# Hybrid block: state recurrences, attention, two-direction scan and masked routed operations

A Trainium2 kernel in raw Bass, and a series of changes to it. Each change is traced through the code, then its result is given.

The activations stay in `X`, 128 partitions by 1024 columns: four groups of 32 channels, each group holding four batch items of 256 tokens. One `nc.Block` gives each engine that it uses its own program, and semaphores such as `s["bank filled"]`, `s["state"]` and `s["normalised"]` order the engines over SBUF buffers and the eight banks of `ps`. The two recurrences run through `recur_tensor`: `bank_fill` puts 32 steps of inputs into a bank, each step adds a state matmul, the scalar engine writes the next state, and `bank_out` projects a finished bank that `add_bank_out` adds to `X`. Normalisations, softmax attention, a two-direction scan with decays and the routed attention or feed-forward operations reuse the same banks in sequence.

## The kernel

This version passes the check below. Parts that the changes do not touch are left out, as marked.

~~~python
from contextlib import ExitStack
import numpy as np
import concourse.bass as bass
from concourse import mybir
ALU = mybir.AluOpType
ACT = mybir.ActivationFunctionType
F32 = mybir.dt.float32
BF16 = mybir.dt.bfloat16
U32 = mybir.dt.uint32
I32 = mybir.dt.int32
AX = mybir.AxisListType.X
P = 128
B, C, T = 16, 32, 256
G = P // C
J = B // G
N = J * T
HALF = N // 2
TT = T // P
HEADS = 4
HD = C // HEADS
E2 = 2 * C
NS = 16
PH = E2 // HEADS
K = 4
NB, NOPS, HID = 33, 19, 128
ARENA = 29696
STATES = B * (T + 1)
BANKS = 8
STEP_BANK = HALF // B
assert BANKS * STEP_BANK == T
UNITS = 3 * B
STEPS = (4, 3, 3)
assert np.prod(STEPS) >= NB
EPS = 1e-5
MASKED = -1e30
ROWS = 2 * G * HEADS
WEIGHTS = [
    ("ident", P), ("centre", P), ("avg_by_group", G), ("block", P), ("eps", 1), ("one", 1),
    ("L0_W_in", P), ("L0_BmT", P), ("L0_AT", P), ("L0_Cm", P), ("L0_W_outT", P),
    ("L0_D", 1), ("L0_b_in", 1), ("L0_W_inT", E2), ("L0_beta", 1), ("L0_gamma", 1), ("L0_b_out", 1),
    ("L1_w1T", P), ("L1_w2T", P), ("L1_waT", P),
    ("L1_b1", 1), ("L1_b2", 1), ("L1_ba", 1), ("L1_a1", 1), ("L1_a2", 1), ("L1_aa", 1),
    ("neg_ident", P), ("ones32", C), ("group_mask", G),
    ("L2_wqT", P), ("L2_wkT", P), ("L2_wvT", P),
    ("L2_A_q", P), ("L2_A_k", P), ("L2_A_v", P), ("L2_B_qT", P), ("L2_B_kT", P), ("L2_B_vT", P),
    ("cos", T), ("sin", T), ("head_mask", G * HEADS), ("L2_wo_by_head", C),
# ... lines 47 to 53 left out
COL = {}
NW = 0
# ... lines 56 to 58 left out
CONSTS = [("identb", P), ("zeros", P), ("mask_above", P), ("mask_below", P), ("zeros2", P)]
CCOL = {}
NC = 0
# ... lines 62 to 64 left out
def hybrid_block(nc, x, weights, consts, w1, b1, w2, b2, wq, wk, wv, wo, attn_mask, ffn_mask, out):
    with ExitStack() as ctx:
        def sb(name, shape, dt=F32):
            return ctx.enter_context(nc.sbuf_tensor(name, shape, dt))
        class Signals(dict):
            def __missing__(self, what):
                self[what] = ctx.enter_context(nc.semaphore("s_" + what.replace(" ", "_")))
                return self[what]
        s = Signals()
        class Chain:
            def __init__(self, eng, sem):
                self.eng, self.sem, self.n = eng, sem, 0
            def __call__(self, ins):
                self.n += 1
                ins.then_inc(self.sem, 1)
                self.eng.wait_ge(self.sem, self.n)
        ps = ctx.enter_context(nc.psum_tensor("ps", [P, 8, HALF], F32))
        wsb = sb("wsb", [P, NW])
        csb = sb("csb", [P, NC], BF16)
        def W(name, rows=P):
            at, w = COL[name]
            return wsb[0:rows, at:at + w]
        def CB(name, rows=P):
            at, w = CCOL[name]
            return csb[0:rows, at:at + w]
        def CB_pair(first, second):
            assert CCOL[first][0] + CCOL[first][1] == CCOL[second][0]
            return csb[:, CCOL[first][0]:CCOL[second][0] + CCOL[second][1]]
        def banks(a, b):
            return ps[:, a:b, :].rearrange("p a b -> p (a b)")
        X = sb("X", [P, N])
# ... lines 96 to 118 left out
            def __init__(self):
                self.at = 0
# ... lines 121 to 170 left out
        Xj = X[:].rearrange("p (j t) -> p j t", j=J)
        def halves(t):
            return [t[:, h * HALF:(h + 1) * HALF] for h in range(2)]
        def norm_tensor(pe, n):
            for h in range(2):
                pe.wait_ge(s["X ready"], n + 1)
                nc.tensor.matmul(ps[:, h, :], W("centre"), halves(X)[h], start=True, stop=True).then_inc(s["centred"], 1)
            for h in range(2):
                pe.wait_ge(s["squares"], 2 * n + h + 1)
                for jt in range(h * 4, h * 4 + 4):
                    mm = nc.tensor.matmul(ps[:, 6 + h, jt * G:(jt + 1) * G], sq[:, jt * P:(jt + 1) * P], W("avg_by_group"),
                                          start=True, stop=True)
                mm.then_inc(s["variance"], 1)
            for h in range(2):
                pe.wait_ge(s["1/sigma"], 2 * n + h + 1)
                for jt in range(h * 4, h * 4 + 4):
                    mm = nc.tensor.matmul(ps[:, 2 + h, (jt % 4) * P:(jt % 4 + 1) * P],
                                          sq[:, jt * P:(jt + 1) * P], W("ident"),
                                          start=True, stop=True)
                mm.then_inc(s["1/sigma rows"], 1)
        def norm_vector(dve, n):
            for h in range(2):
                dve.wait_ge(s["squares"], 2 * n + h + 1)
                nc.vector.tensor_copy(halves(xc)[h], ps[:, h, :]).then_inc(s["centred copy"], 1)
            for h in range(2):
                dve.wait_ge(s["sigma"], 2 * n + h + 1)
                cols = sigma[:, h * 4 * G:(h + 1) * 4 * G]
                nc.vector.reciprocal(cols, cols).then_inc(s["1/sigma by token"], 1)
                dve.wait_ge(s["1/sigma by token"], 2 * n + h + 1)
                nc.vector.tensor_copy(halves(sq)[h].rearrange("p (a c) -> p a c", c=C),
                                      cols.unsqueeze(2).to_broadcast([P, 4 * G, C])).then_inc(s["1/sigma"], 1)
            for h in range(2):
                dve.wait_ge(s["1/sigma rows"], 2 * n + h + 1)
                dve.wait_ge(s["centred copy"], 2 * n + h + 1)
                nc.vector.tensor_tensor(halves(xn)[h], halves(xc)[h], ps[:, 2 + h, :], ALU.mult).then_inc(s["normalised"], 1)
        def norm_scalar(act, n):
            act.preload_act_table(ACT.Sqrt)
            for h in range(2):
                act.wait_ge(s["centred"], 2 * n + h + 1)
                nc.scalar.activation(halves(sq)[h], ps[:, h, :], ACT.Square).then_inc(s["squares"], 1)
            for h in range(2):
                act.wait_ge(s["variance"], 2 * n + h + 1)
                cols = slice(h * 4 * G, (h + 1) * 4 * G)
                nc.scalar.activation(sigma[:, cols], ps[:, 6 + h, cols], ACT.Sqrt, bias=W("eps")).then_inc(s["sigma"], 1)
        xnj = xn[:].rearrange("p (j t) -> p j t", j=J)
        def fills(n, k, g):
            return G * (BANKS * n + k) + g
        def bank_fill(pe, n, k, g, rows, w_in):
            group = slice(C * g, C * (g + 1))
            if g > 0:
                pe.wait_ge(s["bank filled"], fills(n, k, g))
            nc.tensor.matmul(ps[0:rows, k, g * P:(g + 1) * P], w_in[group, C * g:C * g + rows],
                             xnj[group, :, STEP_BANK * k:STEP_BANK * (k + 1)], start=(g == 0), stop=True, skip_group_check=True)\
                .then_inc(s["bank filled"], 1)
        def bank_out(k, g, rows, w_out):
            mm = nc.tensor.matmul(ps[C * g:C * g + C, k, 0:P], w_out, states[0:rows, g, :, STEP_BANK * k + 1:STEP_BANK * (k + 1) + 1],
                                  start=True, stop=True)
            if g == G - 1:
                mm.then_inc(s["bank out"], 1)
        def step_columns(k, rows, t):
            return ps[0:rows, k, :].rearrange("p (b t) -> p b t", t=STEP_BANK)[:, :, t]
        def recur_tensor(pe, n, rows, w_in, w_state, w_out):
            for t in range(T):
                k, r = t // STEP_BANK, t % STEP_BANK
                if r == 0 and n == 0:
                    pe.wait_ge(s["bank biased"], k + 1)
                if r == 0 and n == 1:
                    pe.wait_ge(s["bank filled"], fills(n, k, G))
                if t > 0:
                    pe.wait_ge(s["state"], n * T + t)
                nc.tensor.matmul(step_columns(k, rows, r), w_state, states[0:rows, :, :, t].rearrange("p g j -> p (g j)"),
                                 start=False, stop=True, skip_group_check=True).then_inc(s["pre-state"], 1)
                if k > 0 and r in (4, 7, 10, 13):
                    bank_out(k - 1, (r - 4) // 3, rows, w_out)
                if k < BANKS - 1 and r in (17, 20, 23, 26):
                    if n == 0 and k + 1 == 6 and r == 17:
                        pe.wait_ge(s["L0 skip added"], 2)
                    if n == 1 and STEP_BANK * (k + 1) == P and r == 17:
                        pe.wait_ge(s["F input"], 2)
                    bank_fill(pe, n, k + 1, (r - 17) // 3, rows, w_in)
            pe.wait_ge(s["state"], (n + 1) * T)
            for g in range(G):
                bank_out(BANKS - 1, g, rows, w_out)
        def recur_scalar(act, n, rows, func):
            for t in range(T):
                act.wait_ge(s["pre-state"], n * T + t + 1)
                nc.scalar.activation(states[0:rows, :, :, t + 1].rearrange("p g j -> p (g j)"),
                                     step_columns(t // STEP_BANK, rows, t % STEP_BANK), func).then_inc(s["state"], 1)
        def add_bank_out(dve, n, k):
            dve.wait_ge(s["bank out"], BANKS * n + k + 1)
            cols = Xj[:, :, STEP_BANK * k:STEP_BANK * (k + 1)]
            return nc.vector.tensor_tensor(cols, cols, ps[:, k, 0:P].rearrange("p (j t) -> p j t", j=J), ALU.add)
        def gate(dve, link, d, j):
            dve.wait_ge(s["M products"], 3 * B * d + 12 * (j + 1))
            link(nc.vector.scalar_tensor_tensor(yg[:, j, :], xf[:, j, :], W(("fwd", "bwd")[d] + "_D"), ps[:, 6 + j % 2, :],
                                                ALU.mult, ALU.add))
            dve.wait_ge(s["M z"], 4 * (d + 1))
            nc.vector.tensor_tensor(yg[:, j, :], yg[:, j, :], zf[:, j, :], ALU.mult).then_inc(s["M y"], 1)
        def decay_part(link, d, part):
            rows, dst = cs[ROWS * d:ROWS * (d + 1), :, :], c3[ROWS * part:ROWS * (part + 1), :, :]
            link(nc.vector.tensor_copy(dst, rows))
            if part < 2:
                link(nc.vector.tensor_tensor(rows, rows, dst, ALU.subtract))
        def decay_operand(d, k):
            sums = c3[:, :, 1 - d:1 - d + T]
            if k < G:
                return nc.vector.tensor_scalar(key_side[d][k // 2][:, k % 2, :].rearrange("p (j t) -> p j t", j=J), sums,
                                               W("key_rows")[:, k:k + 1], W("query_ones")[:, k:k + 1], ALU.mult, ALU.add)
            h = k - G
            return nc.vector.tensor_scalar(query_side[d][:, h, :].rearrange("p (j t) -> p j t", j=J), sums,
                                           W("query_rows")[:, h:h + 1], W("key_minus_ones")[:, h:h + 1], ALU.mult, ALU.add)
# ... lines 282 to 333 left out
        M_BLOCKS = (((0, 0), (0, 1), (1, 1)), ((0, 0), (1, 0), (1, 1)))
        block = ctx.enter_context(nc.Block())
        @block.sync
        def _(sp):
            sp.dma_start(Xj, xr).then_inc(s["x loaded"], 16)
            l0 = COL["L1_w1T"][0]
            sp.dma_start(wsb[:, 0:l0], weights[:, 0:l0]).then_inc(s["L0 weights loaded"], 16)
            sp.dma_start(wsb[:, l0:], weights[:, l0:]).then_inc(s["weights loaded"], 16)
            sp.dma_start(csb[:], consts).then_inc(s["consts loaded"], 16)
            sp.dma_start(masks[:, 0, :], attn_mask.rearrange("(a n) o -> a (n o)", a=1)).then_inc(s["masks loaded"], 16)
            sp.dma_start(masks[:, 1, :], ffn_mask.rearrange("(a n) o -> a (n o)", a=1)).then_inc(s["masks loaded"], 16)
            sp.wait_ge(s["M weights"], 1)
            sp.wait_ge(s["normalised"], 8)
# ... lines 347 to 351 left out
            def attention(i, op, n):
                for m, w in enumerate((wq, wk, wv, wo)):
                    sp.dma_start(w4[:, m, :], w[bass.ds(i, 1), bass.ds(op, 1), :, :].rearrange("a b c d -> (a b) c d")
                                 .to_broadcast([G, C, C])).then_inc(s["R attention weights"], 16)
            def feed_forward(i, op, n, step):
                at = (bass.ds(i, 1), bass.ds(op, 1))
                sp.dma_start(w1s, w1[at[0], at[1], :, :].rearrange("a b c d -> (a b) c d").to_broadcast([G, C, HID]))\
                    .then_inc(s["R first weights"], 16)
                sp.wait_ge(s["R ffn written"], n * 2)
                sp.dma_start(b1s, b1[at[0], at[1], :].rearrange("a b (c d) -> (a b c) d", d=1)).then_inc(s["R ffn weights"], 16)
                sp.dma_start(w2s, w2[at[0], at[1], :, :].rearrange("a b c d -> (a b c) d")).then_inc(s["R ffn weights"], 16)
                sp.dma_start(b2s, b2[at[0], at[1], :].rearrange("a b (c d) -> (a b) c d", d=1).to_broadcast([G, C, 1]))\
                    .then_inc(s["R ffn weights"], 16)
# ... lines 365 to 369 left out
        def _(pe):
            pe.wait_ge(s["L0 weights loaded"], 16)
            nc.tensor.matmul(ps[:, 4, 0:P], W("L0_W_in", E2), W("L0_BmT", E2), start=True, stop=True)
            nc.tensor.matmul(ps[:, 4, P:2 * P], W("L0_Cm", E2), W("L0_W_outT", E2), start=True, stop=True)
            nc.tensor.matmul(ps[0:E2, 5, 0:1], W("L0_W_inT", C), W("L0_beta", C), start=True, stop=True).then_inc(s["L0 folds"], 1)
            pe.wait_ge(s["L0 z bias"], 1)
            nc.tensor.matmul(ps[:, 4, 2 * P:3 * P], W("L0_W_in", E2), d_wout[:], start=True, stop=True)
            nc.tensor.matmul(ps[:, 5, 2:3], W("L0_BmT", E2), z_b[:], start=True, stop=True)
            nc.tensor.matmul(ps[:, 5, 1:2], d_wout[:], z_b[:], start=True, stop=True).then_inc(s["L0 folds"], 1)
            norm_tensor(pe, 0)
            pe.wait_ge(s["L0 weights"], 1)
            pe.wait_ge(s["normalised"], 2)
            for g in range(G):
                bank_fill(pe, 0, 0, g, NS, u_w[:])
            for h in range(2):
                nc.tensor.matmul(ps[:, 6 + h, :], g2[:], halves(xn)[h], start=True, stop=True).then_inc(s["L0 skip"], 1)
            recur_tensor(pe, 0, NS, u_w[:], W("L0_AT", NS)[:, 0:NS], g1[0:NS, 0:C])
            pe.wait_ge(s["weights loaded"], 16)
            for i, w in enumerate("qkv"):
                mm = nc.tensor.matmul(ps[:, 0, i * P:(i + 1) * P], W("L2_A_" + w, HD), W(f"L2_B_{w}T", HD), start=True, stop=True)
            mm.then_inc(s["lora products"], 1)
            pe.wait_ge(s["gn done"], 1)
            for i, w in enumerate(("L1_w2T", "L1_w1T", "L1_waT")):
                for h in range(2):
                    nc.tensor.matmul(ps[:, 2 * i + h, :], W(w), halves(xn)[h], start=True, stop=True).then_inc(s["L1 proj"], 1)
            queries = pm[:, 1, :].rearrange("p (j t) -> p j t", j=J)
            pe.wait_ge(s["L1 prelu"], 2)
# ... lines 397 to 445 left out
            mm.then_inc(s["L2 proj"], 1)
            pe.wait_ge(s["consts loaded"], 16)
            pe.wait_ge(s["L2 values by token"], 1)
            pe.wait_ge(s["L2 rotated"], 2)
            q = qk[:, 0, :].rearrange("p (j t) -> p j t", j=J)
            for u in range(UNITS + 5):
                if u < UNITS:
                    b, part = u // 3, u % 3
                    j, g = b // G, b % G
                    if b < G and part == 0:
                        pe.wait_ge(s["L2 keys"] if g % 2 else s["L2 keys scalar"], g // 2 + 1)
                    if u >= 3:
                        pe.wait_ge(s["L2 exp"], u - 2)
# ... lines 459 to 481 left out
                if u >= 5 and (u - 5) % 3 == 0 and (u - 5) // 3 < B:
# ... lines 483 to 485 left out
                    if b >= 2:
                        pe.wait_ge(s["L2 added"], b - 1)
                    for qt, kt in ((0, 0), (1, 0), (1, 1)):
                        for h in range(HEADS):
# ... lines 490 to 494 left out
                if u >= 7 and (u - 7) % 3 == 0:
                    b = (u - 7) // 3
                    pe.wait_ge(s["L2 attended"], b + 1)
                    nc.tensor.matmul(ps[C * (b % G):C * (b % G) + C, 6 + b % 2, T:2 * T], W("L2_wo_by_head"),
                                     oat[:, (b % G) * T:(b % G + 1) * T], start=True, stop=True).then_inc(s["L2 out"], 1)
            norm_tensor(pe, 2)
            pe.wait_ge(s["normalised"], 6)
            for h in range(2):
                nc.tensor.matmul(ps[:, 4 + h, :], W("F_WT"), halves(xn)[h], start=True, stop=True).then_inc(s["F proj"], 1)
            pe.wait_ge(s["F row stats"], 1)
            nc.tensor.matmul(ps[:, 6, 0:2], W("avg_g"), fst[:, 0:2], start=True, stop=True).then_inc(s["F stats"], 1)
            pe.wait_ge(s["F input"], 1)
            for g in range(G):
                bank_fill(pe, 1, 0, g, C, W("ident"))
            recur_tensor(pe, 1, C, W("ident"), W("F_VT", C)[:, 0:C], W("ident", C)[:, 0:C])
            norm_tensor(pe, 3)
            pe.wait_ge(s["normalised"], 8)
            for h in range(2):
                mm = nc.tensor.matmul(ps[0:2 * ROWS, 4 + h, :], W("M_dtW"), halves(xn)[h], start=True, stop=True)
            mm.then_inc(s["M dt proj"], 1)
            def project_x(d):
                off = (K - 1) * d
                for gp in range(2):
                    for h in range(2):
                        for gl in range(2):
                            mm = nc.tensor.matmul(ps[E2 * gl:E2 * (gl + 1), 2 * gp + h, :], wx[:, d, :],
                                                  xs[:, 2 * h:2 * h + 2, 2 * gp + gl, off:off + T], start=True, stop=True)
                        mm.then_inc(s["M x proj"], 1)
            def project_z(d):
                for gp in range(2):
                    for h in range(2):
                        nc.tensor.matmul(ps[:, 2 * gp + h, :], W(("fwd", "bwd")[d] + "_z")[:, gp * P:(gp + 1) * P], halves(xn)[h],
                                         start=True, stop=True).then_inc(s["M z proj"], 1)
            def project_out(d):
                pe.wait_ge(s["M squares"], J * (d + 1))
                for bank, lhs, rhs, done in ((4, W("avg_e"), zf, s["M mean squares"]), (6, wout[:, d, :], yg, s["M out"])):
                    for h in range(2):
                        for gp in range(2):
                            mm = nc.tensor.matmul(ps[2 * C * gp:2 * C * (gp + 1), bank + h, :], lhs,
                                                  rhs[:, 2 * h:2 * h + 2, gp * T:(gp + 1) * T], start=True, stop=True)
                        mm.then_inc(done, 1)
# ... lines 536 to 545 left out
            for d in range(2):
# ... lines 547 to 559 left out
                for i in range(2):
                    if d == 1:
                        pe.wait_ge(s["M mean squares saved"] if i == 0 else s["M out saved"], 2 if i == 0 else 1)
                    elif i == 1:
                        pe.wait_ge(s["M dt by token"], 1)
# ... lines 565 to 578 left out
                for n in range(3 * B + 2):
                    if n < 3 * B:
# ... lines 581 to 585 left out
                        if n % 3 == 0:
# ... lines 587 to 590 left out
                            for i, (sk, tq) in enumerate(blocks):
                                mm = nc.tensor.matmul(ps[:, 4 + b % 2, i * P:(i + 1) * P], bz[:, g, j, sk * P:(sk + 1) * P],
                                                      cpj[:, j, tq * P:(tq + 1) * P], start=(i == 0), stop=(i == 2))
                            mm.then_inc(s["M CB"], 1)
                        diag = st_ == tt_
                        if diag:
# ... lines 597 to 680 left out
            def feed_forward(i, op, n, step):
                for k in range(2 * G):
                    if k >= 4:
                        done = s["R relu scalar"] if k % 2 == 0 else s["R relu vector"]
                        pe.wait_ge(done, n * 4 + (k - 4) // 2 + 1)
                    if k < G:
                        pe.wait_ge(s["R first weights spread"], n * G + (k + 1))
                    nc.tensor.matmul(ps[:, k % 4, :], w1z[:, k % G, :], halves(xn)[k // G], start=True, stop=True)\
                        .then_inc(s["R hidden"], 1)
                    if k in (5, 7):
                        h = (k - 5) // 2
                        pe.wait_ge(s["R ffn weights"], n * 48 + 48)
                        for name in ("R relu scalar", "R relu vector"):
                            pe.wait_ge(s[name], n * 4 + (2 * h + 2))
                        for g in range(G):
                            nc.tensor.matmul(ps[C * g:C * g + C, 4 + h, :], w2s, hidden[:, G * h + g, :], start=True, stop=True)\
                                .then_inc(s["R ffn out"], 1)
            routed("tensor", pe, attention, feed_forward)
        @block.scalar
        def _(act):
            norm_scalar(act, 0)
            act.preload_act_table(ACT.Tanh)
            recur_scalar(act, 0, NS, ACT.Tanh)
            act.wait_ge(s["gn stats"], 1)
            nc.scalar.activation(rstd[:], mv[:, :, 1], ACT.Sqrt, bias=W("eps")).then_inc(s["gn sigma"], 1)
            for i, bias in enumerate(("L1_b2", "L1_b1", "L1_ba")):
                act.wait_ge(s["L1 proj"], 2 * i + 2)
                nc.scalar.activation(pr[:, i, :], ps[:, 2 * i:2 * i + 2, :].rearrange("p a b -> p (a b)"), ACT.Identity,
                                     bias=W(bias)).then_inc(s["L1 biased"], 1)
            act.preload_act_table(ACT.Exp)
            for b in range(B + 2):
                if b < B:
                    act.wait_ge(s["L1 minus max"], b + 1)
                    if b >= 3:
                        act.wait_ge(s["L1 turned"], b - 2)
                    for qt in range(TT):
                        ins = nc.scalar.activation(by_query1[:, b % 3, qt * T:(qt + 1) * T], ps[:, b % 3, qt * T:(qt + 1) * T], ACT.Exp,
                                                   bias=softmax1[:, b % 3, 1, qt:qt + 1], accum_out=softmax1[:, b % 3, 2, qt:qt + 1])
                    ins.then_inc(s["L1 exp"], 1)
                if b == 1:
# ... lines 721 to 730 left out
            def keys_scalar(g):
                for h in range(HEADS):
                    gh = g * HEADS + h
                    ins = nc.scalar.activation(kz[:, gh, :, :].rearrange("p j t -> p (j t)"), qk[:, 1, :], ACT.Copy,
                                               scale=W("head_mask")[:, gh:gh + 1])
                ins.then_inc(s["L2 keys scalar"], 1)
# ... lines 737 to 740 left out
            for u in range(UNITS + 2):
                if u == 1:
                    keys_scalar(2)
                if u < UNITS:
# ... lines 745 to 748 left out
                    for h in range(heads):
                        ins = nc.scalar.activation(by_query[:, u % 3, h * width:(h + 1) * width],
                                                   ps[:, u % 3, h * width:(h + 1) * width], ACT.Exp,
                                                   bias=softmax[:, u % 3, 1, h:h + 1], scale=HD ** -0.5,
                                                   accum_out=softmax[:, u % 3, 2, h:h + 1])
                    ins.then_inc(s["L2 exp"], 1)
                if u >= 2:
                    v = u - 2
                    act.wait_ge(s["L2 turned"], v + 1)
                    if v >= 6:
                        act.wait_ge(s["L2 pv"], v // 3 - 1)
                    nc.scalar.activation(prob6[:, v % 6, :], ps[:, 3 + v % 3, :], ACT.Copy).then_inc(s["L2 turned saved"], 1)
            norm_scalar(act, 2)
            act.wait_ge(s["F variance"], 1)
            nc.scalar.activation(fst[:, 3:4], fst[:, 3:4], ACT.Sqrt, bias=W("eps")).then_inc(s["F sigma"], 1)
            act.preload_act_table(ACT.Sigmoid)
            recur_scalar(act, 1, C, ACT.Sigmoid)
            norm_scalar(act, 3)
            rows = 2 * ROWS
            act.wait_ge(s["M dt steps"], 1)
            nc.scalar.activation(drow[0:rows, 1, :], drow[0:rows, 1, :], ACT.Exp).then_inc(s["M dt exp"], 1)
            nc.scalar.activation(fst[0:rows, 4:5], W("M_A_log", rows), ACT.Exp).then_inc(s["M dt exp"], 1)
            act.wait_ge(s["M dt exp"], 1)
            nc.scalar.activation(drow[0:rows, 1, :], drow[0:rows, 1, :], ACT.Ln, bias=W("one", rows)).then_inc(s["M dt log"], 1)
            act.preload_act_table(ACT.Silu)
            def gates(d):
                for k in range(4):
                    gp, h = k // 2, k % 2
                    act.wait_ge(s["M z proj"], 4 * d + k + 1)
                    nc.scalar.activation(zf[:, 2 * h:2 * h + 2, gp * T:(gp + 1) * T],
                                         ps[:, k, :].rearrange("p (j t) -> p j t", j=2), ACT.Silu).then_inc(s["M z"], 1)
            def sigmas(d):
                for h in range(2):
                    act.wait_ge(s["M mean squares"], 2 * d + h + 1)
                    nc.scalar.activation(halves(oat)[h], halves(oat)[h] if d == 0 else ps[:, 4 + h, :], ACT.Sqrt, bias=W("eps"))\
                        .then_inc(s["M sigma"], 1)
            def squares(d, j):
                act.wait_ge(s["M y"], J * d + j + 1)
                nc.scalar.activation(zf[:, j, :], yg[:, j, :], ACT.Square).then_inc(s["M squares"], 1)
            gates(0)
            for d in range(2):
                name = ("fwd", "bwd")[d]
                if d == 1:
                    act.wait_ge(s["M y"], J)
                for k in range(4):
# ... lines 794 to 801 left out
                if d == 1:
                    for h in range(2):
                        act.wait_ge(s["M mean squares"], h + 1)
                        nc.scalar.activation(halves(oat)[h], ps[:, 4 + h, :], ACT.Copy).then_inc(s["M mean squares saved"], 1)
                act.wait_ge(s["M bc"], 2 * d + 1)
                nc.scalar.activation(bp, banks(4, 6), ACT.Silu, bias=W(name + "_bB")).then_inc(s["M B"], 1)
                act.wait_ge(s["M bc"], 2 * d + 2)
                nc.scalar.activation(cp, banks(6, 8), ACT.Silu, bias=W(name + "_bC")).then_inc(s["M C"], 1)
                if d == 1:
                    gates(1)
                act.preload_act_table(ACT.Exp)
                for n in range(3 * B):
                    count = 3 * B * d + n
                    act.wait_ge(s["M exponent"], count + 1)
                    if count >= 3:
                        act.wait_ge(s["M gram"], count - 2)
                    nc.scalar.activation(decay[:, n % 3, :], ps[:, n % 4, :], ACT.Exp).then_inc(s["M decay"], 1)
                    if n % 12 == 6 and n > 12:
                        squares(d, n // 12 - 1)
                    if d == 1 and n == 2:
                        act.wait_ge(s["M mean squares saved"], 2)
                        sigmas(0)
                        act.preload_act_table(ACT.Exp)
                squares(d, J - 1)
                act.preload_act_table(ACT.Silu if d == 0 else ACT.Sqrt)
            act.wait_ge(s["M forward added"], 1)
            sigmas(1)
            norm_scalar(act, 4)
            def attention(i, op, n):
                for m, dst in enumerate((rq[:, 0, :], rq[:, 1, :], oat[:])):
                    act.wait_ge(s["R proj"], n * 3 + (m + 1))
                    nc.scalar.activation(dst, banks(2 * m, 2 * m + 2), ACT.Copy).then_inc(s["R copied"], 1)
                act.wait_ge(s["R values turned"], n + 1)
                nc.scalar.activation(vt[:].rearrange("p a b -> p (a b)"), banks(6, 8), ACT.Copy).then_inc(s["R values by token"], 1)
                for b in range(B):
                    act.wait_ge(s["R scores T"], n * B + (b + 1))
                    if b >= 2:
                        act.wait_ge(s["R pv"], n * B + (b - 1))
                    nc.scalar.activation(prob[:, b % 2, 0:HALF], ps[:, b % 4, :], ACT.Exp, scale=C ** -0.5).then_inc(s["R exp"], 1)
            def feed_forward(i, op, n, step):
                act.preload_act_table(ACT.Relu)
                act.wait_ge(s["R ffn weights"], n * 48 + 48)
                for k in range(0, 2 * G, 2):
                    act.wait_ge(s["R hidden"], n * 8 + (k + 1))
                    nc.scalar.activation(hidden[:, k, :], ps[:, k % 4, :], ACT.Relu, bias=b1s).then_inc(s["R relu scalar"], 1)
            routed("scalar", act, attention, feed_forward)
        @block.vector
        def _(dve):
            link = Chain(dve, s["vector step"])
            dve.wait_ge(s["x loaded"], 16)
            nc.vector.memset(states[:, :, :, 0:1], 0.0).then_inc(s["X ready"], 1)
            dve.wait_ge(s["L0 weights loaded"], 16)
            nc.vector.tensor_scalar(d_wout[:], W("L0_W_outT", E2), W("L0_D", E2), None, ALU.mult).then_inc(s["L0 d_wout"], 1)
            dve.wait_ge(s["L0 folds"], 1)
            nc.vector.tensor_tensor(z_b[:], W("L0_b_in", E2), ps[0:E2, 5, 0:1], ALU.add).then_inc(s["L0 d_wout"], 1)
            dve.wait_ge(s["L0 d_wout"], 2)
            nc.vector.scalar_tensor_tensor(u_w[:], ps[:, 4, 0:P], W("L0_gamma"), W("block"), ALU.mult, ALU.mult)
            nc.vector.tensor_tensor(g1[:], W("block"), ps[:, 4, P:2 * P], ALU.mult).then_inc(s["L0 z bias"], 1)
            dve.wait_ge(s["L0 folds"], 2)
            nc.vector.scalar_tensor_tensor(g2[:], ps[:, 4, 2 * P:3 * P], W("L0_gamma"), W("block"), ALU.mult, ALU.mult)
            nc.vector.tensor_copy(u_b[:], ps[:, 5, 2:3])
            nc.vector.tensor_tensor(o_b[:], W("L0_b_out"), ps[:, 5, 1:2], ALU.add).then_inc(s["L0 weights"], 1)
            norm_vector(dve, 0)
            def bias_bank(k):
                dve.wait_ge(s["bank filled"], fills(0, k, G))
                nc.vector.tensor_scalar(ps[0:NS, k, :], ps[0:NS, k, :], u_b[0:NS], None, ALU.add).then_inc(s["bank biased"], 1)
            bias_bank(0)
            for h in range(2):
                dve.wait_ge(s["L0 skip"], h + 1)
                nc.vector.scalar_tensor_tensor(halves(X)[h], ps[:, 6 + h, :], o_b[:], halves(X)[h], ALU.add, ALU.add)\
                    .then_inc(s["L0 skip added"], 1)
            dve.wait_ge(s["L0 skip added"], 2)
            bias_bank(1)
            dve.wait_ge(s["masks loaded"], 32)
            either = flags.rearrange("p n o -> p (n o)")[:, 0:NB * NOPS]
            link(nc.vector.tensor_tensor(acting[:, 0:NB * NOPS], masks[:, 0, :], masks[:, 1, :], ALU.max))
# ... lines 878 to 896 left out
            nc.vector.tensor_copy(lora[:].rearrange("p a b -> p (a b)"), ps[:, 0, 0:3 * P])
            dve.wait_ge(s["gn sigma"], 1)
            link(nc.vector.reciprocal(rstd[:], rstd[:]))
            for j in range(J):
# ... lines 901 to 913 left out
            def prelu(i, slope):
                dve.wait_ge(s["L1 biased"], i + 1)
                link(nc.vector.tensor_scalar(pm[:, i, :], pr[:, i, :], 0.0, W(slope), ALU.min, ALU.mult))
                nc.vector.scalar_tensor_tensor(pm[:, i, :], pr[:, i, :], 0.0, pm[:, i, :], ALU.max, ALU.add)\
                    .then_inc(s["L1 prelu"], 1)
# ... lines 919 to 955 left out
            def keys_vector(g):
                for h in range(HEADS):
                    gh = g * HEADS + h
                    ins = nc.vector.tensor_scalar(kz[:, gh, :, :].rearrange("p j t -> p (j t)"), qk[:, 1, :],
                                                  W("head_mask")[:, gh:gh + 1], None, ALU.mult)
                ins.then_inc(s["L2 keys"], 1)
            for u in range(UNITS + 6):
# ... lines 963 to 982 left out
                if u >= 6 and (u - 6) % 3 == 0 and (u - 6) // 3 < B:
                    b = (u - 6) // 3
                    dve.wait_ge(s["L2 pv"], b + 1)
                    if b >= G:
                        dve.wait_ge(s["L2 out"], b - G + 1)
                    nc.vector.tensor_copy(oat[:, (b % G) * T:(b % G + 1) * T], ps[:, 6 + b % 2, 0:T]).then_inc(s["L2 attended"], 1)
                if u >= 8 and (u - 8) % 3 == 0:
                    b = (u - 8) // 3
                    dve.wait_ge(s["L2 out"], b + 1)
                    rows = X[C * (b % G):C * (b % G) + C, (b // G) * T:(b // G + 1) * T]
                    ins = nc.vector.tensor_tensor(rows, rows, ps[C * (b % G):C * (b % G) + C, 6 + b % 2, T:2 * T], ALU.add)
                    ins.then_inc(s["L2 added"] if b < B - 1 else s["X ready"], 1)
            norm_vector(dve, 2)
            for h in range(2):
# ... lines 997 to 1004 left out
            link(nc.vector.tensor_tensor(fst[:, 4:5], fst[:, 2:3], fst[:, 2:3], ALU.mult))
            nc.vector.tensor_tensor(fst[:, 3:4], fst[:, 3:4], fst[:, 4:5], ALU.subtract).then_inc(s["F variance"], 1)
            dve.wait_ge(s["F sigma"], 1)
            link(nc.vector.reciprocal(fst[:, 3:4], fst[:, 3:4]))
            link(nc.vector.tensor_tensor(fst[:, 5:6], fst[:, 3:4], W("F_gamma"), ALU.mult))
            link(nc.vector.tensor_tensor(fst[:, 6:7], fst[:, 2:3], fst[:, 5:6], ALU.mult))
            link(nc.vector.tensor_tensor(fst[:, 6:7], W("F_beta"), fst[:, 6:7], ALU.subtract))
            for tc in range(TT):
                cols = slice(tc * P, (tc + 1) * P)
                nc.vector.tensor_scalar(xn[:].rearrange("p (j t) -> p j t", j=J)[:, :, cols],
                                        banks(4, 6).rearrange("p (j t) -> p j t", j=J)[:, :, cols], fst[:, 5:6], fst[:, 6:7],
                                        ALU.mult, ALU.add).then_inc(s["F input"], 1)
            nc.vector.memset(wbc.rearrange("p a b c -> p (a b c)"), 0.0)
            nc.vector.memset(xs[:, :, :, 0:K - 1], 0.0)
# ... lines 1019 to 1035 left out
            nc.vector.scalar_tensor_tensor(drow[0:rows, 1, :], drow[0:rows, 0, :], -1.0, drow[0:rows, 0, :], ALU.mult, ALU.min)\
                .then_inc(s["M dt steps"], 1)
            dve.wait_ge(s["M dt log"], 1)
            nc.vector.scalar_tensor_tensor(drow[0:rows, 3, :], drow[0:rows, 0, :], 0.0, drow[0:rows, 1, :], ALU.max, ALU.add)\
                .then_inc(s["M dt"], 1)
# ... lines 1041 to 1055 left out
            for d, name in enumerate(("fwd", "bwd")):
# ... lines 1057 to 1070 left out
                def split_b(g):
                    nc.vector.tensor_scalar(bz[:, g, :, :].rearrange("p j t -> p (j t)"), bp, W("group_mask")[:, g:g + 1],
                                            None, ALU.mult).then_inc(s["M B split"], 1)
# ... lines 1074 to 1079 left out
                for n in range(3 * B):
                    b, count = n // 3, 3 * B * d + n
                    dve.wait_ge(s["M CB"], B * d + b + 1)
                    dve.wait_ge(s["M decay"], count + 1)
                    if count >= 3:
# ... lines 1085 to 1101 left out
                    if d == 1 and n % 12 == 8:
                        dve.wait_ge(s["M sigma"], 2)
                        cols = slice((n // 12) * T, (n // 12 + 1) * T)
                        link(nc.vector.reciprocal(oat[:, cols], oat[:, cols]))
                        link(nc.vector.tensor_tensor(projected[:, cols], projected[:, cols], oat[:, cols], ALU.mult))
                        ins = nc.vector.tensor_tensor(X[:, cols], X[:, cols], projected[:, cols], ALU.add)
                        if n == 44:
                            ins.then_inc(s["M forward added"], 1)
                gate(dve, link, d, J - 1)
            for h in range(2):
                dve.wait_ge(s["M sigma"], 2 + h + 1)
                link(nc.vector.reciprocal(halves(oat)[h], halves(oat)[h]))
                dve.wait_ge(s["M out"], 2 + h + 1)
# ... lines 1115 to 1162 left out
            def feed_forward(i, op, n, step):
                dve.wait_ge(s["R first weights"], n * 16 + 16)
                for g in range(G):
                    nc.vector.tensor_scalar(w1z[:, g, :], w1s, W("group_mask")[:, g:g + 1], None, ALU.mult)\
                        .then_inc(s["R first weights spread"], 1)
                dve.wait_ge(s["R ffn weights"], n * 48 + 48)
                def out_half(h):
                    dve.wait_ge(s["R ffn out"], n * 8 + 4 * (h + 1))
                    nc.vector.tensor_scalar(halves(xn)[h], ps[:, 4 + h, :], b2s, None, ALU.add).then_inc(s["R ffn written"], 1)
                for k in range(1, 2 * G, 2):
                    if k == 2 * G - 1:
                        out_half(0)
                        dve.wait_ge(s["R ffn written"], n * 2 + 1)
                        pick(step)
                    dve.wait_ge(s["R hidden"], n * 8 + (k + 1))
                    nc.vector.tensor_scalar(hidden[:, k, :], ps[:, k % 4, :], b1s, 0.0, ALU.add, ALU.max)\
                        .then_inc(s["R relu vector"], 1)
                out_half(1)
                dve.wait_ge(s["R ffn written"], n * 2 + 2)
# ... lines 1182 to 1184 left out
def _grouped(w):
    out = np.zeros((P, P), np.float32)
    for g in range(G):
        out[C * g:C * g + w.shape[0], C * g:C * g + w.shape[1]] = w
    return out
def _slots(v):
    out = np.zeros(v.shape[:-1] + (G, C), np.float32)
    out[..., :, :v.shape[-1]] = v[..., None, :]
    return out.reshape(v.shape[:-1] + (P,))
def _pack(a):
    w = np.zeros((P, NW), np.float32)
    def put(name, v):
        at, width = COL[name]
        v = np.asarray(v, np.float32)
        if v.ndim == 1:
            v = v[:, None]
        assert v.shape[1] == width, (name, v.shape)
        w[:v.shape[0], at:at + width] = v
# ... lines 1203 to 1208 left out
    put("avg_g", np.tile(np.eye(C), (G, G)) / G)
# ... lines 1210 to 1218 left out
    put("L0_W_in", np.tile(a["L0_conv_W_in"], (1, G)))
# ... lines 1220 to 1222 left out
    put("L0_W_outT", np.tile(a["L0_conv_W_out"].T, (1, G)))
# ... lines 1224 to 1227 left out
    put("L0_gamma", np.tile(a["L0_conv_gamma"], G))
    put("L0_b_out", np.tile(a["L0_conv_b_out"], G))
# ... lines 1230 to 1238 left out
    for n in "qkv":
        put(f"L2_A_{n}", np.tile(a["L2_attn_lora_A_" + n], (1, G)))
        put(f"L2_B_{n}T", np.tile(a["L2_attn_lora_B_" + n].T, (1, G)))
    freq = (1.0 / np.float32(10000.0) ** (np.arange(0, HD, 2, dtype=np.float32) / HD)).astype(np.float32)
    angle = np.arange(T, dtype=np.float32)[:, None] * freq[None, :]
    put("cos", np.tile(np.repeat(np.cos(angle), 2, axis=1).T, (P // HD, 1)))
    put("sin", np.tile(np.repeat(np.sin(angle), 2, axis=1).T, (P // HD, 1)))
    put("F_WT", _grouped(a["L2_ffn_W"].T))
    put("F_VT", _grouped(a["L2_ffn_V"].T))
    put("F_gamma", np.tile(a["L2_ffn_gamma"], G))
    put("F_beta", np.tile(a["L2_ffn_beta"], G))
    dtw, dtb, alog = (np.zeros(n + (2, 2, G, HEADS), np.float32) for n in ((P,), (), ()))
    for d, name in enumerate(("fwd", "bwd")):
        m = {k: a[f"L3_attn_{name}_{k}"] for k in ("in_proj", "conv_w", "conv_b", "A_log", "dt_bias", "D", "norm_w", "out_proj")}
        taps = m["conv_w"].T if d == 0 else m["conv_w"].T[::-1]
        put(name + "_proj", np.tile(m["in_proj"][:, E2:2 * E2 + 2 * NS], (K, 1)))
# ... lines 1255 to 1259 left out
        put(name + "_bx", np.tile(m["conv_b"][:E2], 2))
        put(name + "_bB", _slots(m["conv_b"][E2:E2 + NS]))
        put(name + "_bC", _slots(m["conv_b"][E2 + NS:]))
        put(name + "_D", np.tile(np.repeat(m["D"], PH), 2))
        put(name + "_norm", np.tile(m["norm_w"], 2))
# ... lines 1265 to 1276 left out
    for name, v in (("key_rows", of_group * use[:, None]), ("query_ones", of_group * (1 - use[:, None])),
                    ("query_rows", of_head * (1 - use[:, None])), ("key_minus_ones", -1 * of_head * use[:, None])):
        put(name, np.tile(v, (3, 1)))
    put("avg_e", np.repeat(np.repeat(np.eye(2), E2, axis=0), C, axis=1) / E2)
    return w
def _pack_consts(dtype):
    c = np.zeros((P, NC), np.float32)
    def put(name, v):
        at, width = CCOL[name]
        c[:v.shape[0], at:at + width] = v
    r = np.arange(P)
    put("identb", np.eye(P))
    put("mask_above", np.where(r[None, :] > r[:, None], MASKED, 0))
    put("mask_below", np.where(r[None, :] < r[:, None], MASKED, 0))
    return c.astype(dtype)
def _words(mask):
    padded = np.zeros(mask.shape + (4,), np.uint8)
    padded[..., 0] = mask.view(np.uint8)
    return padded.view(np.int32)[..., 0]
def kernel(**inputs):
# ... lines 1297 to 1309 left out
    args = {k: nc.dram_tensor(k, v.shape, mybir.dt.from_np(v.dtype), kind="ExternalInput").ap() for k, v in arrays.items()}
    args["out"] = nc.dram_tensor("out", (B, C, 16, 16), F32, kind="ExternalOutput").ap()
# ... lines 1312 to 1314 left out
~~~

## The check

Each version is built for the chip and then run in the instruction-level simulator with its race detector on. The run must end, and the outputs must be finite and agree with the reference within bounds. A version can fail by a data race (a PSUM bank conflict among them), a semaphore race, a deadlock, NaN or inf, wrong values, a read of memory that it has not written, or a refusal by the build. The simulator fills memory that was never written with NaN and refuses most reads of bytes that still belong to an earlier tile.

## Change 1, to the kernel above

~~~diff
--- before.py
+++ after.py
@@ -213,15 +213,11 @@
                 cols = slice(h * 4 * G, (h + 1) * 4 * G)
                 nc.scalar.activation(sigma[:, cols], ps[:, 6 + h, cols], ACT.Sqrt, bias=W("eps")).then_inc(s["sigma"], 1)
         xnj = xn[:].rearrange("p (j t) -> p j t", j=J)
-        def fills(n, k, g):
-            return G * (BANKS * n + k) + g
-        def bank_fill(pe, n, k, g, rows, w_in):
-            group = slice(C * g, C * (g + 1))
-            if g > 0:
-                pe.wait_ge(s["bank filled"], fills(n, k, g))
-            nc.tensor.matmul(ps[0:rows, k, g * P:(g + 1) * P], w_in[group, C * g:C * g + rows],
-                             xnj[group, :, STEP_BANK * k:STEP_BANK * (k + 1)], start=(g == 0), stop=True, skip_group_check=True)\
-                .then_inc(s["bank filled"], 1)
+        def bank_fill(n, k, g, rows, w_in):
+            mm = nc.tensor.matmul(ps[0:rows, k, g * P:(g + 1) * P], w_in[:, C * g:C * g + rows],
+                                  xnj[:, :, STEP_BANK * k:STEP_BANK * (k + 1)], start=(g == 0), stop=True, skip_group_check=True)
+            if g == G - 1:
+                mm.then_inc(s["bank filled"], 1)
         def bank_out(k, g, rows, w_out):
             mm = nc.tensor.matmul(ps[C * g:C * g + C, k, 0:P], w_out, states[0:rows, g, :, STEP_BANK * k + 1:STEP_BANK * (k + 1) + 1],
                                   start=True, stop=True)
@@ -234,8 +230,6 @@
                 k, r = t // STEP_BANK, t % STEP_BANK
                 if r == 0 and n == 0:
                     pe.wait_ge(s["bank biased"], k + 1)
-                if r == 0 and n == 1:
-                    pe.wait_ge(s["bank filled"], fills(n, k, G))
                 if t > 0:
                     pe.wait_ge(s["state"], n * T + t)
                 nc.tensor.matmul(step_columns(k, rows, r), w_state, states[0:rows, :, :, t].rearrange("p g j -> p (g j)"),
@@ -247,7 +241,7 @@
                         pe.wait_ge(s["L0 skip added"], 2)
                     if n == 1 and STEP_BANK * (k + 1) == P and r == 17:
                         pe.wait_ge(s["F input"], 2)
-                    bank_fill(pe, n, k + 1, (r - 17) // 3, rows, w_in)
+                    bank_fill(n, k + 1, (r - 17) // 3, rows, w_in)
             pe.wait_ge(s["state"], (n + 1) * T)
             for g in range(G):
                 bank_out(BANKS - 1, g, rows, w_out)
@@ -380,7 +374,7 @@
             pe.wait_ge(s["L0 weights"], 1)
             pe.wait_ge(s["normalised"], 2)
             for g in range(G):
-                bank_fill(pe, 0, 0, g, NS, u_w[:])
+                bank_fill(0, 0, g, NS, u_w[:])
             for h in range(2):
                 nc.tensor.matmul(ps[:, 6 + h, :], g2[:], halves(xn)[h], start=True, stop=True).then_inc(s["L0 skip"], 1)
             recur_tensor(pe, 0, NS, u_w[:], W("L0_AT", NS)[:, 0:NS], g1[0:NS, 0:C])
@@ -505,7 +499,7 @@
             nc.tensor.matmul(ps[:, 6, 0:2], W("avg_g"), fst[:, 0:2], start=True, stop=True).then_inc(s["F stats"], 1)
             pe.wait_ge(s["F input"], 1)
             for g in range(G):
-                bank_fill(pe, 1, 0, g, C, W("ident"))
+                bank_fill(1, 0, g, C, W("ident"))
             recur_tensor(pe, 1, C, W("ident"), W("F_VT", C)[:, 0:C], W("ident", C)[:, 0:C])
             norm_tensor(pe, 3)
             pe.wait_ge(s["normalised"], 8)
@@ -863,7 +857,7 @@
             nc.vector.tensor_tensor(o_b[:], W("L0_b_out"), ps[:, 5, 1:2], ALU.add).then_inc(s["L0 weights"], 1)
             norm_vector(dve, 0)
             def bias_bank(k):
-                dve.wait_ge(s["bank filled"], fills(0, k, G))
+                dve.wait_ge(s["bank filled"], k + 1)
                 nc.vector.tensor_scalar(ps[0:NS, k, :], ps[0:NS, k, :], u_b[0:NS], None, ALU.add).then_inc(s["bank biased"], 1)
             bias_bank(0)
             for h in range(2):
~~~

The change makes `bank_fill` contract over all 128 partitions, drops its waits between groups and the wait at `n == 1`, and signals `bank filled` once per bank, after the last group. Two things are to be checked: whether the columns of `u_w` and `W("ident")` that each group takes are zero outside that group's rows, and whether every consumer of a bank runs after all four of its fills.

`u_w` is the product of `ps[:, 4, 0:P]`, `W("L0_gamma")` and `W("block")`. `g2` carries the same factor and is already contracted over all 128 rows for `L0 skip`, which keeps the groups apart because `block` is zero off its 32 by 32 diagonal blocks. Columns `C * g:C * g + rows` of `u_w` are thus zero outside rows 32g to 32g+31, and so are those of the identity `W("ident")`. `normalised` at 2, or `F input`, covers all partitions of `xn`, so the 96 extra rows are finite and add zeros.

A 128-row fill uses all four row groups, so no two fills sit in different row tiles. Matmuls complete in program order, so the increment at `g == G - 1` covers four fills. At `n == 0`, `bias_bank` waits for `k + 1`, and the bank's first step waits for `bank biased`. At `n == 1` the PE's own `start=False` matmul follows the fills in program order, and the scalar engine reads only after `pre-state`.

Verdict: it passes the check.

Result: the version passed the check.

## Change 2, on top of change 1

This one passes the check and is taken as given; some later changes start from it.

~~~diff
--- before.py
+++ after.py
@@ -31,6 +31,8 @@
 UNITS = 3 * B
 STEPS = (4, 3, 3)
 assert np.prod(STEPS) >= NB
+SPARE_ROWS, SPARE_COLS = 32, 256
+SPARE_NOT_AT = (4, 7, 10, 13, 17, 20, 23, 26)
 EPS = 1e-5
 MASKED = -1e30
 ROWS = 2 * G * HEADS
@@ -225,7 +227,11 @@
                 mm.then_inc(s["bank out"], 1)
         def step_columns(k, rows, t):
             return ps[0:rows, k, :].rearrange("p (b t) -> p b t", t=STEP_BANK)[:, :, t]
+        def spare_matmul(k):
+            nc.tensor.matmul(ps[P - SPARE_ROWS:P, k, 0:SPARE_COLS], CB("identb")[:, P - SPARE_ROWS:P],
+                             CB_pair("mask_above", "mask_below")[:, 0:SPARE_COLS], start=True, stop=True)
         def recur_tensor(pe, n, rows, w_in, w_state, w_out):
+            pe.wait_ge(s["consts loaded"], 16)
             for t in range(T):
                 k, r = t // STEP_BANK, t % STEP_BANK
                 if r == 0 and n == 0:
~~~

## Change 3, on top of change 2

~~~diff
--- before.py
+++ after.py
@@ -240,6 +240,8 @@
                     pe.wait_ge(s["state"], n * T + t)
                 nc.tensor.matmul(step_columns(k, rows, r), w_state, states[0:rows, :, :, t].rearrange("p g j -> p (g j)"),
                                  start=False, stop=True, skip_group_check=True).then_inc(s["pre-state"], 1)
+                if r not in SPARE_NOT_AT:
+                    spare_matmul(k)
                 if k > 0 and r in (4, 7, 10, 13):
                     bank_out(k - 1, (r - 4) // 3, rows, w_out)
                 if k < BANKS - 1 and r in (17, 20, 23, 26):
~~~

The change calls `spare_matmul(k)` after the recurrence matmul at steps not in `SPARE_NOT_AT`, writing partitions 96 to 127 of bank `k`. Two things are to be checked: whether the `start=True` of that matmul leaves data and written-bits of `ps[0:rows, k, :]` intact, and whether every earlier reader of partitions 96 to 127 in bank `k` has finished before the write.

`rows` is 16 at `n == 0` and 32 at `n == 1`, so `ps[0:rows, k, :]` lies in partitions 0 to 31. The spare output is `ps[96:128, k, 0:256]`. By the Trainium skill, "PSUM — Partial Sum Buffer", a starting matmul clears bits over its bank in only the quadrants it writes. That is quadrant 3 here, so the fills, their bits and the scalar engine's reads in quadrant 0 are untouched.

At `n == 0`, `normalised` at 2 closes the norm's reads of banks 0 to 3 and of the variances in 6 and 7; `L0 weights` closes banks 4 and 5. The skip reads of banks 6 and 7 end before `L0 skip added` reaches 2, awaited at `k` of 5. At `n == 1`, `F input` follows `F sigma`, which closes the earlier reads; its second read of banks 4 and 5 is awaited at `k` of 3. `bank_out(k, ...)` runs only after bank `k`'s steps, so `add_bank_out` reads bank `k` after its spare writes.

Verdict: it passes the check.

Result: the version passed the check.

## Change 4, on top of change 2

~~~diff
--- before.py
+++ after.py
@@ -31,7 +31,7 @@
 UNITS = 3 * B
 STEPS = (4, 3, 3)
 assert np.prod(STEPS) >= NB
-SPARE_ROWS, SPARE_COLS = 32, 256
+SPARE_ROWS, SPARE_COLS = P, P
 SPARE_NOT_AT = (4, 7, 10, 13, 17, 20, 23, 26)
 EPS = 1e-5
 MASKED = -1e30
@@ -228,25 +228,28 @@
         def step_columns(k, rows, t):
             return ps[0:rows, k, :].rearrange("p (b t) -> p b t", t=STEP_BANK)[:, :, t]
         def spare_matmul(k):
-            nc.tensor.matmul(ps[P - SPARE_ROWS:P, k, 0:SPARE_COLS], CB("identb")[:, P - SPARE_ROWS:P],
+            nc.tensor.matmul(ps[0:SPARE_ROWS, (k + 2) % BANKS, 0:SPARE_COLS], CB("identb")[:, 0:SPARE_ROWS],
                              CB_pair("mask_above", "mask_below")[:, 0:SPARE_COLS], start=True, stop=True)
         def recur_tensor(pe, n, rows, w_in, w_state, w_out):
-            pe.wait_ge(s["consts loaded"], 16)
             for t in range(T):
                 k, r = t // STEP_BANK, t % STEP_BANK
+                if n == 0 and t == 0:
+                    pe.wait_ge(s["consts loaded"], 16)
+                if n == 0 and k == 4 and r == 0:
+                    pe.wait_ge(s["L0 skip added"], 2)
+                if n == 1 and k == 2 and r == 0:
+                    pe.wait_ge(s["F input"], 2)
                 if r == 0 and n == 0:
                     pe.wait_ge(s["bank biased"], k + 1)
                 if t > 0:
                     pe.wait_ge(s["state"], n * T + t)
                 nc.tensor.matmul(step_columns(k, rows, r), w_state, states[0:rows, :, :, t].rearrange("p g j -> p (g j)"),
                                  start=False, stop=True, skip_group_check=True).then_inc(s["pre-state"], 1)
+                if t % STEP_BANK not in SPARE_NOT_AT:
+                    spare_matmul(k)
                 if k > 0 and r in (4, 7, 10, 13):
                     bank_out(k - 1, (r - 4) // 3, rows, w_out)
                 if k < BANKS - 1 and r in (17, 20, 23, 26):
-                    if n == 0 and k + 1 == 6 and r == 17:
-                        pe.wait_ge(s["L0 skip added"], 2)
-                    if n == 1 and STEP_BANK * (k + 1) == P and r == 17:
-                        pe.wait_ge(s["F input"], 2)
                     bank_fill(n, k + 1, (r - 17) // 3, rows, w_in)
             pe.wait_ge(s["state"], (n + 1) * T)
             for g in range(G):
~~~

The change calls a 128-row `spare_matmul` at most steps, aims it at bank `(k + 2) % BANKS`, and moves the waits on `consts loaded`, `L0 skip added` and `F input`. Two things are to be checked: whether `add_bank_out` has read banks 0 and 1 before the spare writes at `k` of 6 and 7, and whether the moved waits precede the first spare write into banks 6 and 4 respectively.

The spare matmul writes all 128 partitions of bank `(k + 2) % BANKS`, so `k` of 6 gives bank 0 and `k` of 7 gives bank 1. At `n == 1`, `bank_out(0, ...)` writes bank 0 at steps 36 to 45 and its last matmul raises `bank out` to 9. `add_bank_out` waits for `BANKS * n + k + 1`, also 9, and then reads `ps[:, 0, 0:P]` on the vector engine.

From `F input` at 2, awaited at `k` of 2, the PE's only waits are on `state`, which the scalar engine raises after `pre-state` alone. The wait on `bank biased` is for `n == 0` only. At step 192 the spare matmul therefore writes bank 0 with nothing to show that the vector engine has finished reading it.

The moved waits hold: `L0 skip added` at 2 precedes the first spare write into bank 6 at `k` of 4, and `F input` at 2 precedes bank 4 at `k` of 2. Bank 0 is left with an unordered vector read and PE write in the same quadrants.

Verdict: it fails with a data race.

Result: the version failed with a data race.

~~~text
PsumBankConflict: PSUM bank conflict (core 0): PE WRITE(ps) and the earlier DVE READ(ps) both use PSUM bank 0, partitions 0-31, and nothing orders them: the earlier instruction is DVE instruction #483 and engine PE is only synchronized with DVE instructions through #471. Two engines may not access one 2048-byte PSUM bank within the same 32-partition quadrant at the same time, reads included and whether or not their bytes overlap (here partitions 0-127 on DVE and 0-127 on PE): the bank is one single-ported RAM per partition and the hardware does not arbitrate. On trn2 the NEFF runs to completion and NRT reports TRAINIUM_NC_ERROR_TYPE_PSUM_COLLISION (NRT_EXEC_COMPLETED_WITH_ERR, code 1004), a colliding read can return corrupted data and a colliding Activation or DVE write is mostly dropped; measured for every pairing of a PE write, an Activation read or write and a DVE read or write in one block, clean across quadrants and across banks. Order the two with a semaphore wait, or put them on different banks. (neuron-cc's scheduler fences such pairs, in a pass concourse does not run; Tile serializes the accesses to each PSUM bank.)
[cut]
~~~

## Change 5, on top of change 2

~~~diff
--- before.py
+++ after.py
@@ -31,7 +31,7 @@
 UNITS = 3 * B
 STEPS = (4, 3, 3)
 assert np.prod(STEPS) >= NB
-SPARE_ROWS, SPARE_COLS = 32, 256
+SPARE_ROWS, SPARE_COLS = 64, 128
 SPARE_NOT_AT = (4, 7, 10, 13, 17, 20, 23, 26)
 EPS = 1e-5
 MASKED = -1e30
@@ -240,6 +240,8 @@
                     pe.wait_ge(s["state"], n * T + t)
                 nc.tensor.matmul(step_columns(k, rows, r), w_state, states[0:rows, :, :, t].rearrange("p g j -> p (g j)"),
                                  start=False, stop=True, skip_group_check=True).then_inc(s["pre-state"], 1)
+                if r not in SPARE_NOT_AT:
+                    spare_matmul(k)
                 if k > 0 and r in (4, 7, 10, 13):
                     bank_out(k - 1, (r - 4) // 3, rows, w_out)
                 if k < BANKS - 1 and r in (17, 20, 23, 26):
~~~

The change sets the spare matmul to 64 rows by 128 columns and calls `spare_matmul(k)` after the recurrence matmul at steps not in `SPARE_NOT_AT`. Two things are to be checked: whether clearing written-bits in partitions 64 to 127 of bank `k` leaves the sums in `ps[0:rows, k, :]` intact, and whether no other engine still needs those partitions of bank `k` at the write.

With `SPARE_ROWS` at 64 the matmul takes columns 64 to 127 of `identb` and writes `ps[64:128, k, 0:128]`. Its `start=True` clears bits in bank `k` for quadrants 2 and 3, the ones it writes. The fills and the `start=False` recurrence matmuls write at most partitions 0 to 31, which is quadrant 0. Their bits stay set, so each step still adds to its filled input, and `recur_scalar` reads a quadrant the spare matmul never enters.

Partitions 64 to 127 of bank `k` had other readers before. At `n == 0` the norm reads end with `normalised` at 2 and the fold reads of banks 4 and 5 with `L0 weights`. The skip reads of banks 6 and 7 end with `L0 skip added` at 2, awaited at `k` of 5. At `n == 1` the PE holds `F input` at 1, raised after `F sigma`, and waits for 2 at `k` of 3, before bank 4. `add_bank_out` reads bank `k` only after `bank_out(k, ...)`, issued in the following bank's steps or after the loop; groups 2 and 3 overwrite columns 0 to 127 there.

Verdict: it passes the check.

Result: the version passed the check.

## Change 6, on top of change 2

~~~diff
--- before.py
+++ after.py
@@ -240,6 +240,8 @@
                     pe.wait_ge(s["state"], n * T + t)
                 nc.tensor.matmul(step_columns(k, rows, r), w_state, states[0:rows, :, :, t].rearrange("p g j -> p (g j)"),
                                  start=False, stop=True, skip_group_check=True).then_inc(s["pre-state"], 1)
+                if t % STEP_BANK not in SPARE_NOT_AT:
+                    spare_matmul(k)
                 if k > 0 and r in (4, 7, 10, 13):
                     bank_out(k - 1, (r - 4) // 3, rows, w_out)
                 if k < BANKS - 1 and r in (17, 20, 23, 26):
~~~

The change calls `spare_matmul(k)` after the recurrence matmul whenever `t % STEP_BANK` is not in `SPARE_NOT_AT`, with the 32-row, 256-column shape kept. Two things are to be checked: whether its output region and zero region are disjoint from the accumulating `step_columns` of bank `k`, and whether `bank_out(k, ...)` overwrites the spare values in the columns that `add_bank_out` reads.

`t % STEP_BANK` runs from 0 to 31 in each bank, and eight values are excluded, so 24 spare matmuls go to each bank. Each writes `ps[96:128, k, 0:256]` and clears bits over bank `k` in quadrant 3. `step_columns` covers 16 partitions at `n == 0` and 32 at `n == 1`, all in quadrant 0. Output and zero region are both disjoint from the accumulating columns. Reads left over from the `L0 skip` and `F input` stages in banks 6, 7 and 4, 5 are closed by the waits for 2 at `k` of 5 and 3.

The last spare matmul into bank `k` is at remainder 31. `bank_out(k, ...)` is issued at remainders 4, 7, 10 and 13 of the next bank, or after the loop for bank 7. Group 3 writes `ps[96:128, k, 0:P]` with `start=True`, replacing columns 0 to 127, and raises `bank out`. Matmuls complete in program order, and `add_bank_out` reads only `ps[:, k, 0:P]` after that count. Columns 128 to 255 keep spare values that it never reads.

Verdict: it passes the check.

Result: the version passed the check.

## Change 7, on top of change 2

~~~diff
--- before.py
+++ after.py
@@ -31,7 +31,7 @@
 UNITS = 3 * B
 STEPS = (4, 3, 3)
 assert np.prod(STEPS) >= NB
-SPARE_ROWS, SPARE_COLS = 32, 256
+SPARE_ROWS, SPARE_COLS = P, P
 SPARE_NOT_AT = (4, 7, 10, 13, 17, 20, 23, 26)
 EPS = 1e-5
 MASKED = -1e30
@@ -240,6 +240,8 @@
                     pe.wait_ge(s["state"], n * T + t)
                 nc.tensor.matmul(step_columns(k, rows, r), w_state, states[0:rows, :, :, t].rearrange("p g j -> p (g j)"),
                                  start=False, stop=True, skip_group_check=True).then_inc(s["pre-state"], 1)
+                if r not in SPARE_NOT_AT:
+                    spare_matmul(k)
                 if k > 0 and r in (4, 7, 10, 13):
                     bank_out(k - 1, (r - 4) // 3, rows, w_out)
                 if k < BANKS - 1 and r in (17, 20, 23, 26):
~~~

The change sets the spare matmul to 128 rows by 128 columns and calls `spare_matmul(k)` after the recurrence matmul at steps not in `SPARE_NOT_AT`. Two things are to be checked: whether the filled inputs in `ps[0:rows, k, :]` survive the spare matmul's `start=True` write, and whether `recur_scalar` can read its `step_columns` of bank `k` without the spare matmul accessing the same bank and quadrant.

The spare matmul now writes `ps[0:128, k, 0:128]` with `start=True`. Columns 0 to 127 of `ps[0:rows, k, :]` hold the fill of group 0, which is overwritten. The bits of columns 128 to 511 in quadrant 0 are left clear as well, so the next `start=False` step overwrites there where it should add. The filled inputs do not survive, a fault that shows only when the outputs are compared.

An earlier fault arises at step 0. The PE issues the recurrence matmul, which raises `pre-state` to 1. Remainder 0 is not in `SPARE_NOT_AT`, so `spare_matmul(0)` follows at once, with no wait before it and no increment on it. The PE's next wait, `state` at 1, comes after it. `recur_scalar` waits for `pre-state` at 1, which covers the recurrence matmul alone, and then reads `step_columns(0, 16, 0)`, partitions 0 to 15 of bank 0. The PE is free to write partitions 0 to 127 of that bank meanwhile. Nothing orders a scalar read and a PE write in one bank and quadrant.

Verdict: it fails with a data race.

Result: the version failed with a data race.

~~~text
PsumBankConflict: PSUM bank conflict (core 0): Activation READ(ps) and the earlier PE WRITE(ps) both use PSUM bank 0, partitions 0-31, and nothing orders them: the earlier instruction is PE instruction #32 and engine Activation is only synchronized with PE instructions through #31. Two engines may not access one 2048-byte PSUM bank within the same 32-partition quadrant at the same time, reads included and whether or not their bytes overlap (here partitions 0-127 on PE and 0-15 on Activation): the bank is one single-ported RAM per partition and the hardware does not arbitrate. On trn2 the NEFF runs to completion and NRT reports TRAINIUM_NC_ERROR_TYPE_PSUM_COLLISION (NRT_EXEC_COMPLETED_WITH_ERR, code 1004), a colliding read can return corrupted data and a colliding Activation or DVE write is mostly dropped; measured for every pairing of a PE write, an Activation read or write and a DVE read or write in one block, clean across quadrants and across banks. Order the two with a semaphore wait, or put them on different banks. (neuron-cc's scheduler fences such pairs, in a pass concourse does not run; Tile serializes the accesses to each PSUM bank.)
[cut]
~~~

## Change 8, on top of change 2

~~~diff
--- before.py
+++ after.py
@@ -31,7 +31,7 @@
 UNITS = 3 * B
 STEPS = (4, 3, 3)
 assert np.prod(STEPS) >= NB
-SPARE_ROWS, SPARE_COLS = 32, 256
+SPARE_ROWS, SPARE_COLS = 64, 128
 SPARE_NOT_AT = (4, 7, 10, 13, 17, 20, 23, 26)
 EPS = 1e-5
 MASKED = -1e30
@@ -240,6 +240,8 @@
                     pe.wait_ge(s["state"], n * T + t)
                 nc.tensor.matmul(step_columns(k, rows, r), w_state, states[0:rows, :, :, t].rearrange("p g j -> p (g j)"),
                                  start=False, stop=True, skip_group_check=True).then_inc(s["pre-state"], 1)
+                if r not in SPARE_NOT_AT:
+                    spare_matmul(k)
                 if k > 0 and r in (4, 7, 10, 13):
                     bank_out(k - 1, (r - 4) // 3, rows, w_out)
                 if k < BANKS - 1 and r in (17, 20, 23, 26):
@@ -760,7 +762,9 @@
                     nc.scalar.activation(prob6[:, v % 6, :], ps[:, 3 + v % 3, :], ACT.Copy).then_inc(s["L2 turned saved"], 1)
             norm_scalar(act, 2)
             act.wait_ge(s["F variance"], 1)
-            nc.scalar.activation(fst[:, 3:4], fst[:, 3:4], ACT.Sqrt, bias=W("eps")).then_inc(s["F sigma"], 1)
+            nc.scalar.activation(fst[:, 3:4], fst[:, 3:4], ACT.Ln, bias=W("eps")).then_inc(s["F log"], 1)
+            act.wait_ge(s["F log"], 1)
+            nc.scalar.activation(fst[:, 3:4], fst[:, 3:4], ACT.Exp, scale=-0.5).then_inc(s["F sigma"], 1)
             act.preload_act_table(ACT.Sigmoid)
             recur_scalar(act, 1, C, ACT.Sigmoid)
             norm_scalar(act, 3)
@@ -780,8 +784,10 @@
             def sigmas(d):
                 for h in range(2):
                     act.wait_ge(s["M mean squares"], 2 * d + h + 1)
-                    nc.scalar.activation(halves(oat)[h], halves(oat)[h] if d == 0 else ps[:, 4 + h, :], ACT.Sqrt, bias=W("eps"))\
-                        .then_inc(s["M sigma"], 1)
+                    nc.scalar.activation(halves(oat)[h], halves(oat)[h] if d == 0 else ps[:, 4 + h, :], ACT.Ln, bias=W("eps"))\
+                        .then_inc(s["M log"], 1)
+                    act.wait_ge(s["M log"], 2 * d + h + 1)
+                    nc.scalar.activation(halves(oat)[h], halves(oat)[h], ACT.Exp, scale=-0.5).then_inc(s["M sigma"], 1)
             def squares(d, j):
                 act.wait_ge(s["M y"], J * d + j + 1)
                 nc.scalar.activation(zf[:, j, :], yg[:, j, :], ACT.Square).then_inc(s["M squares"], 1)
~~~

The change calls a 64-row, 128-column `spare_matmul(k)` at most recurrence steps and replaces the Sqrt into `fst` and `oat` by Ln followed by Exp with scale -0.5. Two things are to be checked: whether the spare writes leave `ps[0:rows, k, :]` intact, and whether `fst[:, 3:4]` and `oat` hold the quantity that the vector engine's code after `F sigma` and `M sigma` expects.

The spare matmul writes `ps[64:128, k, 0:128]` and clears bits in bank `k` for quadrants 2 and 3. `ps[0:rows, k, :]` spans at most partitions 0 to 31, so the fills, their bits and the scalar engine's reads stay in quadrant 0. That place holds.

Before the change `fst[:, 3:4]` held sqrt(v + eps) at `F sigma`. Exp of -0.5 times Ln(v + eps) is 1/sqrt(v + eps), already the inverse. The vector engine still runs `link(nc.vector.reciprocal(fst[:, 3:4], fst[:, 3:4]))` after `F sigma`, which turns it back into sqrt(v + eps). `fst[:, 5:6]` is then `F_gamma` times the deviation, so `F input` is multiplied where it should be divided. `oat` meets the same double inversion: `reciprocal(oat[:, cols], oat[:, cols])` at `n % 12 == 8` for the first direction, and `reciprocal(halves(oat)[h], halves(oat)[h])` for the second.

The waits on `F log` at 1 and `M log` at `2 * d + h + 1` match their increments, so the run ends with finite but wrong outputs.

Verdict: it gives wrong values.

Result: the version gave wrong values.

~~~text
output 0 (16, 32, 16, 16): relative error 6.125e-01 (under 2e-2 is asked for); farthest at (5, 10, 10, 13): 14.320505142211914 for 3.2297446727752686
~~~

## Change 9, on top of change 1

~~~diff
--- before.py
+++ after.py
@@ -214,8 +214,9 @@
                 nc.scalar.activation(sigma[:, cols], ps[:, 6 + h, cols], ACT.Sqrt, bias=W("eps")).then_inc(s["sigma"], 1)
         xnj = xn[:].rearrange("p (j t) -> p j t", j=J)
         def bank_fill(n, k, g, rows, w_in):
-            mm = nc.tensor.matmul(ps[0:rows, k, g * P:(g + 1) * P], w_in[:, C * g:C * g + rows],
-                                  xnj[:, :, STEP_BANK * k:STEP_BANK * (k + 1)], start=(g == 0), stop=True, skip_group_check=True)
+            group = slice(C * g, C * (g + 1))
+            mm = nc.tensor.matmul(ps[0:rows, k, g * P:(g + 1) * P], w_in[group, C * g:C * g + rows],
+                                  xnj[group, :, STEP_BANK * k:STEP_BANK * (k + 1)], start=(g == 0), stop=True, skip_group_check=True)
             if g == G - 1:
                 mm.then_inc(s["bank filled"], 1)
         def bank_out(k, g, rows, w_out):
~~~

The change makes `bank_fill` contract over only the 32 partitions of group `g`, keeping the single `bank filled` increment after the last group and no waits between groups. Two things are to be checked: whether matmuls from different row groups are kept from writing one bank and quadrant of `ps` at the same time, and whether the increment at `g == G - 1` stands for all four fills.

At `n == 0` the four fills of bank 0 are issued back to back. Group 0 takes rows 0 to 31 of `u_w` and `xn` and writes `ps[0:16, 0, 0:128]`; group 1 takes rows 32 to 63 and writes `ps[0:16, 0, 128:256]`. Operands starting at partitions 0 and 32 occupy different row groups of the array, while both outputs lie in bank 0, quadrant 0. The Trainium skill, "PSUM — Partial Sum Buffer", states that two such writes from different row tiles of one tiling mode collide, and that software must order them. The loop `for g in range(G)` has no wait between its calls, so nothing holds group 1 back while group 0 is writing.

The increment at `g == G - 1` does stand for four fills, because matmuls complete in program order; that does not keep their writes apart in time.

A second fault lies at `n == 1`, where the first recurrence matmul, on rows from partition 0, follows group 3's fill of bank 0 without a wait. The pass at `n == 0` runs first, so its groups 0 and 1 collide first.

Verdict: it fails with a data race.

Result: the version failed with a data race.

~~~text
PsumBankConflict: PSUM bank conflict (core 0): PE WRITE(ps) and the earlier PE WRITE(ps) both use PSUM bank 0, partitions 0-31, and nothing orders them: the earlier instruction is PE instruction #25 and engine PE is only synchronized with PE instructions through #24. PSUM collision: two Tensor Engine matmuls from different row tiles (stationary operands at SBUF partitions 0 and 32, tiling mode 32x32) write the same PSUM bank quadrant (partitions 0-15 and 0-15) without ordering. The PE array runs different row tiles of one tiling mode concurrently; on trn2 this is NRT error 1004 (PSUM_COLLISION) at 4 or more fp32 columns per matmul and silently wrong sums at 1-2 columns. Order the two with a semaphore wait, or put them on different banks. (neuron-cc's scheduler fences such pairs, in a pass concourse does not run; Tile serializes the accesses to each PSUM bank.)
[cut]
~~~
